# A change to a kernel

A Trainium2 kernel in raw Bass. Each change is traced through the code before it is run; then its result is given, and at the end why.

## The inputs

The reference program's inputs, by name, type and shape:

~~~text
x: float32 [12500, 64]
src: int32 [212500]
dst: int32 [212500]
edge_attr_64: float32 [212500, 64]
edge_type_8: int32 [212500]
L0_gnn_W1: float32 [64, 128]
L0_gnn_b1: float32 [128]
L0_gnn_gamma: float32 [128]
L0_gnn_bn_beta: float32 [128]
L0_gnn_W2: float32 [128, 64]
L0_gnn_b2: float32 [64]
L0_gnn_scale: float32 [1]
L1_gnn_W: float32 [64, 128]
L1_gnn_b: float32 [64]
L2_gnn_W: float32 [64, 64]
L2_gnn_c: float32 [1]
L3_gnn_conv_weights: float32 [8, 4, 64, 16]
L3_gnn_attn_l: float32 [8, 4, 16]
L3_gnn_attn_r: float32 [8, 4, 16]
L3_gnn_h_bias: float32 [64]
~~~

## The kernel

This version passes the check below. Parts that the changes do not touch are left out, as marked.

~~~python
from contextlib import ExitStack
import concourse.bass as bass
from concourse import mybir
F32 = mybir.dt.float32
BF16 = mybir.dt.bfloat16
I32 = mybir.dt.int32
ALU = mybir.AluOpType
ACT = mybir.ActivationFunctionType
AX = mybir.AxisListType.X
N, E, D, H = 12500, 212500, 64, 128
RELS, HEADS, DH = 8, 4, 16
P = 128
NP, NB = 125, 100
TILES = 4
W = P * TILES
SLOTS = 4
CHUNKS = SLOTS * -(-E // (SLOTS * W))
EP = CHUNKS * W
# ... lines 19 to 23 left out
EVEN = 112
# ... lines 25 to 30 left out
BLOCKS = -(-N // P)
BT = 8
RUN_BITS = 4
RUN = 1 << RUN_BITS
PARTS = 8
PC = PER // PARTS
NK = -(-(P * PC + BLOCKS * (RUN - 1)) // (P * RUN))
# ... lines 38 to 48 left out
HALVES = 2
# ... lines 50 to 57 left out
def build(nc, x, src, dst, edge_attr, edge_type, w0a, b0a, gamma, beta, w0b, b0b, scale0,
          w1, b1, w2, c2, w3, al3, ar3, b3, out):
    with ExitStack() as whole:
# ... lines 61 to 75 left out
        table1 = dram("table1", (N, D), F32)
# ... lines 77 to 80 left out
        scan0 = dram("scan0", (EP, 2 * D), F32)
        scan1 = dram("scan1", (EP, D), F32)
        scan3 = dram("scan3", (EP, 2 * D), F32)
        max_b = dram("max_b", (D, HALF), F32)
        def sb(name, shape, dt, ctx=whole):
            return ctx.enter_context(nc.sbuf_tensor(name, shape, dt))
        def counter(names, ctx):
            return [nc.alloc_semaphore(name=n) for n in names.split()]
# ... lines 89 to 97 left out
        X = sb("X", [NP, NB, D], F32)
        Hn = sb("Hn", [NP, NB, D], F32)
        T = sb("T", [NP, NB, D], F32)
        eps5 = sb("eps5", [NP, 1], F32)
# ... lines 102 to 114 left out
        def bcs(a, at, width=D):
            return a[:, :, None].broadcast_to([NP, at.stop - at.start, width])
        def nodes(a):
            return a.rearrange("(p b) f -> p b f", p=NP)
# ... lines 119 to 128 left out
        def load_indices(sp, rows, sem):
            by_step = rows.rearrange("(h c p k) -> p h c k", h=HALVES, p=P, k=TILES)
            for q in range(IDX_PIECES):
                at = slice(q * STEPS // IDX_PIECES, (q + 1) * STEPS // IDX_PIECES)
                for h in range(HALVES):
                    sp.dma_start(idx_all[:, h, at, :], by_step[:, h, at, :]).then_inc(sem, 16)
        def mark_row(c):
            return marks_g[bass.ds(c * W, W), :].rearrange("(a n) t -> a n t", a=1).broadcast_to([REL_HEADS, W, 2])
        def stepper(eng, sem):
            count = [0]
            def step(ins):
                count[0] += 1
                ins.then_inc(sem, 1)
                eng.wait_ge(sem, count[0])
            return step
        def layernorm_std(act, small, eps5, var_ready, std_ready, k=1, at=slice(0, NB)):
            act.wait_ge(var_ready, k)
            nc.scalar.activation(small[:, 1, at], small[:, 1, at], ACT.Sqrt, bias=eps5, scale=1.0 / D).then_inc(std_ready, 1)
        def layernorm_relu(dve, step, small, xin, hout, var_ready, std_ready, k=1, at=slice(0, NB)):
# ... lines 148 to 162 stand in the diff
            above_f = sb("above_f", [P, P], F32, ctx)
            bins_f = sb("bins_f", [P, BLOCKS], F32, ctx)
# ... lines 165 to 197 left out
            with nc.Block() as block:
                @block.sync
                def _(sp):
# ... lines 201 to 207 left out
                    for p0, p1 in ((0, EVEN), (EVEN, NP)):
                        sp.dma_start(X[p0:p1, :, :], nodes(x)[p0:p1]).then_inc(got_x, 16)
# ... lines 210 to 269 left out
                def _(dve):
                    chain = nc.alloc_semaphore(name="prep_step")
# ... lines 272 to 330 left out
        with nc.cleanup_on_exit(), ExitStack() as ctx:
# ... lines 332 to 336 left out
            before = sb("before", [NP, NB], F32, ctx)
            small = sb("small0", [NP, 2, NB], F32, ctx)
            gathered = counter("gathered0 gathered1 gathered2 gathered3", ctx)
            named, ran, prev_in, prev_out, normed, put, upto_ready, var_ready, std_ready = counter(
# ... lines 341 to 350 left out
            with nc.Block() as block:
# ... lines 352 to 360 left out
                def _(sp):
                    load_indices(sp, src_g, got_idx)
                    sp.wait_ge(normed, 1)
                    sp.dma_start(nodes(table0), Hn[:, :, :]).then_inc(put, 16)
# ... lines 365 to 369 left out
                    sp.wait_ge(put, 16)
# ... lines 371 to 373 left out
                def _(pool):
                    pool.memset(eps5[:, :], 1e-5).then_inc(consts, 1)
                    pool.wait_ge(consts, 1)
                    pool.iota(node_i[:, :], pattern=[[1, NB]], base=0, channel_multiplier=NB).then_inc(named, 1)
                    for b in range(NB):
                        pool.indirect_dma_start(out=rows_p[:, b, :], out_offset=None,
                                                in_=dst_i.rearrange("(r n) -> r n", n=P),
                                                in_offset=bass.IndirectOffsetOnAxis(ap=row_i[:, b:b + 1], axis=0)).then_inc(gathered[b * 4 // NB], 16)
                    for q in range(4):
                        pool.wait_ge(gathered[q], 16 * NB // 4)
                @block.vector
                def _(dve):
# ... lines 386 to 395 left out
                    for q in range(4):
                        at = slice(q * NB // 4, (q + 1) * NB // 4)
                        dve.wait_ge(gathered[q], 16 * NB // 4)
# ... lines 399 to 431 left out
        dest = sb("dest", [P, PARTS, NK], I32, sorting)
# ... lines 433 to 447 left out
        def slot_free(eng, sem, c, each=1, ago=2):
            if not (isinstance(c, int) and c < ago):
                eng.wait_ge(sem, c * each + (1 - ago) * each)
# ... lines 451 to 455 left out
        def softmax_edges(layer):
# ... lines 457 to 459 left out
            with nc.cleanup_on_exit(), ExitStack() as ctx:
# ... lines 461 to 468 left out
                if rel:
                    v_e = buf("v_e", [P, SLOTS, TILES, HALVES * REL_HEADS])
                    wide = buf("wide", [P, 2, TILES, HALVES * D])
# ... lines 472 to 496 left out
                got_mask, got_edge, got_rows, put, put_top = ([sem(f"{n}{b}") for b in range(SLOTS)] for n in (
# ... lines 498 to 507 left out
                with nc.Block() as block:
                    @block.sync
                    def _(sp):
# ... lines 511 to 515 left out
                        def load(c, b, r):
# ... lines 517 to 531 left out
                            for h in range(HALVES):
                                sp.dma_start(part_b[h * D:(h + 1) * D, b, :],
                                             row(part, c + h * STEPS).broadcast_to([D, W])).then_inc(got_mask[b], 16)
                        written_out(STEPS, (1, load))
                        for b in range(SLOTS):
                            sp.wait_ge(put[b], 32 * (STEPS // SLOTS))
# ... lines 538 to 563 left out
                    def _(dve):
# ... lines 565 to 587 left out
                        def maxima(c, b, r):
# ... lines 589 to 610 left out
                            v.tensor_tensor(ps_ex[:, :], ps_ex[:, :], top[:, q, 1:W + 1], ALU.subtract).then_inc(diffed, 1)
# ... lines 612 to 646 left out
                    def _(pe):
                        def count(c, b, r):
# ... lines 649 to 699 left out
                    def _(act):
# ... lines 701 to 728 left out
                        def store(c, b, r):
                            act.wait_ge(copied, c + 1)
                            act.sem_inc(issue, 1)
                            for h in range(HALVES):
                                act.dma_start(edge_rows(scan_out, c + h * STEPS), out_e[:, b, h, :, :]).then_inc(put[b], 16)
# ... lines 734 to 739 left out
        def mean_edges():
            with nc.cleanup_on_exit(), ExitStack() as ctx:
# ... lines 742 to 755 left out
                junk = buf("junk", [P, 4, BLOCKS + PC])
# ... lines 757 to 771 left out
                got_mask, got_rows, put = ([sem(f"{n}{b}") for b in range(SLOTS)] for n in
# ... lines 773 to 794 left out
                with nc.Block() as block:
                    @block.sync
                    def _(sp):
                        def load(c, b, r):
                            slot_free(sp, summed, c, ago=SLOTS)
                            sp.sem_inc(issue, 1)
                            for h in range(HALVES):
                                sp.dma_start(same_b[h * D:(h + 1) * D, b, :],
                                             row(same, c + h * STEPS).broadcast_to([D, W])).then_inc(got_mask[b], 16)
                        def store(c, b, r):
                            sp.wait_ge(copied, c + 1)
                            sp.sem_inc(issue, 1)
                            for h in range(HALVES):
                                sp.dma_start(edge_rows(scan1, c + h * STEPS), out_e[:, b, h, :, :]).then_inc(put[b], 16)
                        steps(sp, STEPS, (0, load), (3, store))
                        for b in range(SLOTS):
                            sp.wait_ge(put[b], 32 * (STEPS // SLOTS))
# ... lines 812 to 893 left out
                    def _(dve):
# ... lines 895 to 911 left out
                        def divide(g):
                            count = [0]
                            def step(ins):
                                count[0] += 1
                                ins.then_inc(split, 1)
                                dve.wait_ge(split, g * 5 + count[0])
# ... lines 918 to 950 left out
        def hyperbolic_edges(c_col, inv_sqrt_c):
            with nc.cleanup_on_exit(), ExitStack() as ctx:
# ... lines 953 to 983 left out
                got_near, got_rows, put = ([sem(f"{n}{b}") for b in range(SLOTS)] for n in ("got_near", "got_rows", "put"))
# ... lines 985 to 993 left out
                with nc.Block() as block:
                    @block.sync
                    def _(sp):
                        sp.dma_start(block_s[:, :], block_g.rearrange("(a n) -> a n", a=1)).then_inc(got_map, 16)
                        sp.dma_start(goes_on[:, :], goes_g.rearrange("(a n) -> a n", a=1).broadcast_to([P, NT])).then_inc(got_map, 16)
# ... lines 999 to 1063 left out
                    def _(act):
                        a = nc.scalar
                        act.wait_ge(placed, 1)
                        a.activation(ps_place[:, :].rearrange("p (k n) -> p k n", n=P),
                                     place[:, None, :].broadcast_to([P, W // P, P]), ACT.Copy).then_inc(spread, 1)
                        def square(c, b, r):
                            act.wait_ge(apart, c + 1)
                            a.activation(diff[:, :, :], diff[:, :, :], ACT.Square).then_inc(squared, 1)
                        def root(c, b, r):
                            act.wait_ge(spaced, c + 1)
                            a.activation(ratio[:, b % 2, :], ratio[:, b % 2, :], ACT.Sqrt).then_inc(rooted, 1)
# ... lines 1075 to 1084 left out
                        def store(c, b, r):
                            act.wait_ge(ran, c * BT + BT)
                            act.sem_inc(issue_a, 1)
                            act.dma_start(run_g[bass.ds(c * (P * BT), P * BT), :].rearrange("(k n) f -> n k f", k=BT),
                                          run[:, b, :, :]).then_inc(put[b], 16)
                        steps(act, CHB, (2, square), (2, root), (2, weigh), (0, move), (3, store))
                        for b in range(SLOTS):
                            act.wait_ge(put[b], 16 * len(range(b, CHB, SLOTS)))
                    @block.vector
                    def _(dve):
# ... lines 1095 to 1099 left out
                        def chain(sem, c, length):
                            count = [0]
                            def step(ins):
                                count[0] += 1
                                assert count[0] <= length
                                ins.then_inc(sem, 1)
                                dve.wait_ge(sem, c * length + count[0])
# ... lines 1107 to 1130 left out
                        def differ(c, b, r):
# ... lines 1132 to 1136 left out
                            v.tensor_tensor(by_halves(diff[:, :, :]), halves_of(ps_src, D + 1)[:, :, :, 0:D],
                                            by_halves(rows_d[:, b, :, :])[:, :, :, 0:D], ALU.subtract).then_inc(apart, 1)
# ... lines 1139 to 1148 left out
                        def ratios(c, b, r):
                            step = chain(r_step, c, 4)
                            q = ratio[:, b % 2, :]
                            dve.wait_ge(rooted, c + 1)
# ... lines 1153 to 1157 left out
                        def messages(c, b, r):
                            dve.wait_ge(weighed, c + 1)
                            v.tensor_tensor(rows_d[:, b, :, D + 1:ROW2], rows_d[:, b, :, D + 1:ROW2],
                                            weight[:, b % 2, :, None].broadcast_to([P, BT, ACC2]), ALU.mult).then_inc(messaged, 1)
                        def runs(c, b, r):
                            dve.wait_ge(multiplied, c + 1)
                            slot_free(dve, put[b], r, each=16, ago=1)
# ... lines 1165 to 1170 left out
                        steps(dve, CHB, (2, differ), (3, messages), (0, compare), (2, distances), (2, ratios), (3, runs))
        def scatter_runs(pool, sem):
            for g in range(PARTS):
# ... lines 1174 to 1184 stand in the diff
        QUARTERS = 4
        FIFTHS = 5
# ... lines 1187 to 1192 stand in the diff
            def __init__(self, ctx, name, K, M, banks_of=None):
                self.K, self.M = K, M
                self.banks = -(-GROUP * M // 512)
                self.wide = self.banks > 1
                self.n = NB if self.wide else GROUPS
                self.per = 1 if self.wide else GROUP
                if banks_of:
                    self.ps_t, self.ps_y = banks_of.ps_t[0:K, :, :], banks_of.ps_y
                else:
                    self.ps_t = ctx.enter_context(nc.psum_tensor(f"{name}_ps_t", [K, 2, 512], F32))
                    self.ps_y = ctx.enter_context(nc.psum_tensor(f"{name}_ps_y", [NP, 2, 2 if self.wide else 1, 512], F32))
                self.rows_t = sb(f"{name}_rows_t", [K, 2, GROUP, NP], F32, ctx)
                self.turned, self.moved, self.multiplied, self.taken = counter(
                    f"{name}_turned {name}_moved {name}_multiplied {name}_taken", ctx)
            def pe(self, pe, rows, weights, lo=0, hi=None, ring=NB):
                hi = hi or self.n
# ... lines 1209 to 1246 left out
        def finish_softmax():
            with nc.cleanup_on_exit(), ExitStack() as ctx:
                big = sb("big", [P, NB * P], F32, ctx)
                UT = 7680
                ut = sb("ut", [P, UT], F32, ctx)
                G = big[0:NP, :].rearrange("p (b f) -> p b f", b=NB)
                Y = big[:, 0:N]
                small = sb("small2", [NP, 4, NB], F32, ctx)
# ... lines 1255 to 1257 left out
                b2row = sb("b2row", [NP, D], F32, ctx)
# ... lines 1259 to 1263 left out
                gathered = counter("n0_gathered0 n0_gathered1 n0_gathered2 n0_gathered3 n0_gathered4", ctx)
                y_sums = sb("y_sums", [H, GROUPS], F32, ctx)
                got_w, ran, sq_ready, rooted, u_ready, turned, moved, hidden, biased, mean_ready, var_done, \
                    std_in, std_out, scaled, relued, z_ready, z_taken, var_ready, std_ready, normed, put, a_step = counter(
# ... lines 1268 to 1271 left out
                def spare(parts, n, m):
                    at, space[0] = space[0], space[0] + n * m
                    assert space[0] <= UT
                    return ut[0:parts, at:at + n * m].rearrange("p (n m) -> p n m", n=n)
                upto = spare(P, PARTS, BLOCKS)
                padded_i = sb("padded_i", [P, 2, HOT], I32, ctx)
                padded = spare(P, PARTS, BLOCKS)
                begin = spare(P, PARTS, BLOCKS)
                goal = spare(P, PARTS, BLOCKS)
                floor = spare(P, PARTS, BLOCKS + 1)
                shift_r = spare(P, PARTS, BLOCKS + 1)
                dest_f = spare(P, PARTS, NK)
                run_no = sb("run_no", [P, NK], F32, ctx)
                trash_no = sb("trash_no", [P, PARTS], F32, ctx)
                junk = spare(P, 2, BLOCKS + 1)
                tiles_i = sb("tiles_i", [P, BLOCKS], I32, ctx)
                tiles_f = spare(P, 1, BLOCKS)[:, 0, :]
                ends = spare(P, 1, BLOCKS)[:, 0, :]
                hollow = spare(P, 1, BLOCKS)[:, 0, :]
                final_i = sb("final_i", [P, BLOCKS], I32, ctx)
                tile_no = sb("tile_no", [MAP, 2, 16], F32, ctx)
                row_no = sb("row_no", [P, 1], F32, ctx)
                reached = spare(MAP, 16, BLOCKS)
                block_t = sb("block_t", [MAP, 2, 16], F32, ctx)
# ... lines 1296 to 1308 stand in the diff
                        sp.dma_start(w_a[:, :], w0a).then_inc(got_w, 16)
                        sp.dma_start(w_b[:, :], w0b).then_inc(got_w, 16)
                        for j, a in enumerate((b0a, gamma, beta)):
                            sp.dma_start(cols[:, j:j + 1], col(a)).then_inc(got_w, 16)
                        sp.dma_start(b2row[:, :], spread_row(b0b, NP)).then_inc(got_w, 16)
                        sp.dma_start(scale_c[:, :], spread_row(scale0, NP)).then_inc(got_w, 16)
                        sp.wait_ge(laid_out, 1)
                        sp.dma_start(block_g.rearrange("(p i) -> p i", i=16), block_n[:, :]).then_inc(put_map, 16)
                        sp.dma_start(goes_g.rearrange("(p i) -> p i", i=16), goes_t[:, :]).then_inc(put_map, 16)
                        sp.dma_start(final_g.rearrange("(b n) -> n b", n=P), final_i[:, :],
                                     allow_slow_non_contiguous=True).then_inc(put_map, 16)
# ... lines 1320 to 1327 stand in the diff
                                  allow_small_or_imprecise_dtypes=True).then_inc(named, 1)
                        pool.iota(tile_no[:, 1, :], pattern=[[1, 16]], base=-1, channel_multiplier=16,
                                  allow_small_or_imprecise_dtypes=True).then_inc(named, 1)
                        pool.iota(row_no[:, :], pattern=[[1, 1]], base=0, channel_multiplier=1,
                                  allow_small_or_imprecise_dtypes=True).then_inc(named, 1)
                        pool.iota(run_no[:, :], pattern=[[P, NK]], base=0, channel_multiplier=1,
# ... lines 1334 to 1350 stand in the diff
                        dve.wait_ge(prefixed, 1)
                        step(v.tensor_scalar(padded_i[:, :, :], ps_y[:, :, 0:HOT], float(RUN - 1), None, ALU.add))
# ... lines 1353 to 1357 left out
                        step(v.tensor_tensor(begin[:, :, :], upto[:, :, :], padded[:, :, :], ALU.subtract))
                        step(v.tensor_tensor(begin[:, 1:PARTS, :], begin[:, 1:PARTS, :],
                                             upto[:, 0:PARTS - 1, last:BLOCKS].broadcast_to([P, PARTS - 1, BLOCKS]), ALU.subtract))
                        step(v.tensor_tensor(flat_b(base), ps_before[:, :, 0:HOT], flat_b(begin), ALU.add))
                        step(v.reduce_sum(ends[:, :], padded[:, :, :].rearrange("p g b -> p b g"), AX))
                        step(v.tensor_scalar(tiles_i[:, :], ends[:, :], float(P - 1), None, ALU.add))
                        step(v.tensor_scalar(tiles_i[:, :], tiles_i[:, :], 7, None, ALU.logical_shift_right))
                        step(v.tensor_copy(tiles_f[:, :], tiles_i[:, :]))
                        step(v.tensor_tensor_scan(out=ends[:, :], data0=tiles_f[:, :], data1=tiles_f[:, :], initial=0.0,
# ... lines 1367 to 1377 left out
                        step(v.tensor_scalar(floor[:, :, 0:BLOCKS], begin[:, :, :], 1.0 / RUN, None, ALU.mult))
                        step(v.tensor_tensor(floor[:, :, BLOCKS:BLOCKS + 1], begin[:, :, last:BLOCKS], padded[:, :, last:BLOCKS], ALU.add))
                        step(v.tensor_scalar(floor[:, :, BLOCKS:BLOCKS + 1], floor[:, :, BLOCKS:BLOCKS + 1], 1.0 / RUN, None, ALU.mult))
                        per = PARTS // 2
# ... lines 1382 to 1384 left out
                        step(v.tensor_scalar(hollow[:, :], ends[:, :], -1.0, float(NT + 1), ALU.mult, ALU.add))
                        step(v.tensor_tensor(hollow[:, :], hollow[:, :], tiles_f[:, :], ALU.mult))
                        step(v.scalar_tensor_tensor(hollow[:, :], ends[:, :], -1.0, hollow[:, :], ALU.add, ALU.add))
                        step(v.tensor_scalar(final_i[:, :], hollow[:, :], float(P), row_no[:, :], ALU.mult, ALU.add))
                        for j in range(2):
                            step(v.tensor_tensor(reached[:, :, :], tile_no[:, j, :][:, :, None].broadcast_to([MAP, 16, BLOCKS]),
                                                 ends[0:MAP, None, :].broadcast_to([MAP, 16, BLOCKS]), ALU.is_ge))
                            step(v.reduce_sum(block_t[:, j, :], reached[:, :, :], AX))
# ... lines 1393 to 1414 stand in the diff
                            step(v.tensor_tensor(t, msg, msg, ALU.mult))
                            step(v.reduce_sum(m2[:, at], t, AX))
                            dve.sem_inc(sq_ready, 1)
                            dve.wait_ge(rooted, q + 1)
                            step(v.tensor_scalar(m2[:, at], m2[:, at], 1e-12, None, ALU.max))
                            step(v.reciprocal(inv[:, at], m2[:, at]))
                            step(v.tensor_tensor(inv[:, at], inv[:, at], f2[:, at], ALU.mult))
                            step(v.tensor_scalar(inv[:, at], inv[:, at], scale_c[:, :], None, ALU.mult))
# ... lines 1423 to 1448 stand in the diff
                        for t in range(2):
                            nc.tensor.matmul(ps_before[:, t, 0:HOT], above_b[:, :], count_b[:, t, :], start=True, stop=True)
                            mm = nc.tensor.matmul(ps_y[:, t, 0:HOT], ones_p[:, :], count_b[:, t, :], start=True, stop=True)
                        mm.then_inc(prefixed, 1)
# ... lines 1453 to 1460 stand in the diff
                                    mm = nc.tensor.transpose(ps_t[:, g % 2, k * NP:(k + 1) * NP], T[:, g * GROUP + k, :],
                                                             ident[0:NP, 0:NP])
                                mm.then_inc(turned, 1)
                            if g >= 1:
                                h = g - 1
                                pe.wait_ge(moved, h + 1)
                                if h >= 2:
# ... lines 1468 to 1474 stand in the diff
                            for z in range(z0, z1):
                                mm = nc.tensor.matmul(ps_z[:, g % 2, (z - z0) * D:(z - z0 + 1) * D],
                                                      Y[:, z * NP:(z + 1) * NP], w_b[:, :], start=True, stop=True)
                            mm.then_inc(z_ready, 1)
# ... lines 1479 to 1490 stand in the diff
                                h = g - 1
                                act.wait_ge(hidden, h + 1)
# ... lines 1493 to 1495 left out
                        for h in range(2):
                            a.activation(ut[:, 0:N // 2], Y[:, h * N // 2:(h + 1) * N // 2], ACT.Square, bias=cols[:, 3:4],
                                         accum_out=cols[:, 4 + 3 * h:5 + 3 * h]).then_inc(var_done, 1)
                            act.wait_ge(var_done, h + 1)
                        a.activation(cols[:, 7:8], cols[:, 7:8], ACT.Identity, bias=eps_h[:, :], scale=1.0 / N).then_inc(var_done, 1)
                        act.wait_ge(var_done, 3)
# ... lines 1502 to 1512 stand in the diff
            step(v.tensor_scalar(yc, y, -0.9, 0.9, ALU.max, ALU.min))
            dve.sem_inc(sem_in, 1)
# ... lines 1515 to 1521 left out
            step(v.tensor_tensor(l1, l1, l2, ALU.subtract))
            step(v.tensor_scalar(l1, l1, 0.5, None, ALU.mult))
            step(v.tensor_scalar(q, q, 0.03, None, ALU.is_lt))
            step(v.tensor_tensor(out_f, out_f, l1, ALU.subtract))
# ... lines 1526 to 1529 left out
        def logarithms(act, sem_in, sem_out, k, s, at=slice(0, NB)):
# ... lines 1531 to 1533 left out
        def norms(dve, step, src_rows, out_n, sem_in, sem_out, k, at=slice(0, NB)):
# ... lines 1535 to 1544 left out
        def finish_mean():
            with nc.cleanup_on_exit(), ExitStack() as ctx:
# ... lines 1547 to 1553 left out
                table_p = sb("table2_s", [P, NB, ROW2], F32, ctx)
                table = table_p[0:NP, :, :]
# ... lines 1556 to 1558 left out
                gathered = counter("n1_gathered0 n1_gathered1 n1_gathered2 n1_gathered3 n1_gathered4", ctx)
                got_w, ran, agg_ready, w_turned, w_moved, var_ready, std_ready, ask_root, root, ask_tanh, \
                    tanhed, ask_log, logged, p_ready, put, tabled, c_ready, c_root, scattered = counter(
# ... lines 1562 to 1564 left out
                EACH = GROUPS // FIFTHS
                halves = [slice(h * NB // 2, (h + 1) * NB // 2) for h in range(2)]
                with nc.Block() as block:
                    @block.sync
                    def _(sp):
# ... lines 1570 to 1573 left out
                        for h, at in enumerate(halves):
                            sp.wait_ge(tabled, h + 1)
                            sp.dma_start(nodes(table2[0:N, :])[:, at, :], table[:, at, :]).then_inc(put, 16)
# ... lines 1577 to 1583 stand in the diff
                        pool.wait_ge(scattered, 16 * PARTS * NK)
                    @block.tensor
                    def _(pe):
# ... lines 1587 to 1589 left out
                        for q in range(FIFTHS + 1):
                            if q < FIFTHS:
# ... lines 1592 to 1597 left out
                    def _(act):
# ... lines 1599 to 1602 left out
                        a.activation(c_cols[:, 1:2], c_cols[:, 0:1], ACT.Sqrt).then_inc(c_root, 1)
                        def roots(k, tile):
                            act.wait_ge(ask_root, k)
                            a.activation(tile, tile, ACT.Sqrt).then_inc(root, 1)
# ... lines 1607 to 1634 left out
                    def _(dve):
# ... lines 1636 to 1648 left out
                        def aggregate(q):
                            at, here = fifth(q), fifth(q % 2)
                            step(v.tensor_copy(G[:, here, D:2 * D], Hn[:, at, :]))
                            dve.wait_ge(gathered[q], 16 * FIFTH)
# ... lines 1653 to 1686 left out
                        for h, at in enumerate(halves):
                            q, g = table[:, at, 0:D], table[:, at, D + 2:ROW2]
                            f1, f2, t1, n1, k_ = s1[:, at], s2[:, at], tmp[:, at], tn[:, at], k1[:, at]
# ... lines 1690 to 1696 left out
                            dve.wait_ge(tanhed, FIFTHS + h + 1)
# ... lines 1698 to 1713 left out
        def finish_hyperbolic():
            with nc.cleanup_on_exit(), ExitStack() as ctx:
# ... lines 1716 to 1726 left out
                got_w, ran, var_ready, std_ready, ask_root, root, ask_tanh, tanhed, ask_exp, exped, h_ready, got_final = counter(
                    "n2_got_w n2_ran n2_var_ready n2_std_ready n2_ask_root n2_root n2_ask_tanh n2_tanhed "
                    "n2_ask_exp n2_exped n2_h n2_got_final", ctx)
                put = counter("n2_put0 n2_put1 n2_put2 n2_put3", ctx)
                put_v, copied, got_idx = counter("n2_putv n2_copied n2_got_idx", ctx)
                EACH = NB // QUARTERS
                den, fac, tmp, zn, th, nf = (s[:, j, :] for j in range(4, 10))
                with nc.Block() as block:
                    @block.sync
                    def _(sp):
# ... lines 1737 to 1744 left out
                        for g in range(NB):
                            sp.wait_ge(copied, g + 1)
                            sp.dma_start(t3s[:, g, :], rows_o[:, g % DEEP, :, :].rearrange("p r f -> p (r f)")).then_inc(put[g % DEEP], 16)
                        for b in range(DEEP):
                            sp.wait_ge(put[b], 16 * NB // DEEP)
# ... lines 1750 to 1768 left out
                    def _(act):
                        a = nc.scalar
                        def power(q):
                            act.wait_ge(ask_exp, q + 1)
                            a.activation(T[:, quarter(q), :], T[:, quarter(q), :], ACT.Exp).then_inc(exped, 1)
                        def length(q):
                            act.wait_ge(ask_root, q + 1)
                            a.activation(zn[:, quarter(q)], zn[:, quarter(q)], ACT.Sqrt).then_inc(root, 1)
# ... lines 1777 to 1781 left out
                        def take(g):
                            act.wait_ge(lin3.multiplied, g + 1)
                            if g >= DEEP:
                                act.wait_ge(put[g % DEEP], 16 * (g // DEEP))
# ... lines 1786 to 1793 left out
                        for q in range(QUARTERS):
                            for g in range(q * EACH, (q + 1) * EACH):
                                at, rest = divmod(g - q * EACH, EACH // len(chain))
# ... lines 1797 to 1803 left out
                    def _(dve):
# ... lines 1805 to 1812 left out
                        for q in range(QUARTERS):
# ... lines 1814 to 1816 left out
                            f1, f2, t1, n1 = fac[:, at], nf[:, at], tmp[:, at], zn[:, at]
# ... lines 1818 to 1838 left out
        def finish_relational():
            with nc.cleanup_on_exit(), ExitStack() as ctx:
                G_p = sb("G3", [P, NB, 2 * D], F32, ctx)
                G = G_p[0:NP, :, :]
                b_row = sb("b3_row", [NP, D], F32, ctx)
                gathered = counter("n3_gathered0 n3_gathered1 n3_gathered2 n3_gathered3 n3_gathered4", ctx)
                got_w, ran, done, put = counter("n3_got_w n3_ran n3_done n3_put", ctx)
                with nc.Block() as block:
                    @block.sync
                    def _(sp):
                        sp.dma_start(b_row[:, :], spread_row(b3, NP)).then_inc(got_w, 16)
                        for q in range(FIFTHS):
                            sp.wait_ge(done, q + 1)
                            sp.dma_start(nodes(out)[:, fifth(q), :], X[:, fifth(q), :]).then_inc(put, 16)
# ... lines 1853 to 1859 stand in the diff
                    def _(dve):
                        v = nc.vector
                        step = stepper(dve, ran)
                        dve.wait_ge(got_w, 16)
                        step(v.tensor_tensor(X[:, :, :], X[:, :, :], b_row[:, None, :].broadcast_to([NP, NB, D]), ALU.add))
                        for q in range(FIFTHS):
                            at = fifth(q)
                            dve.wait_ge(gathered[q], 16 * FIFTH)
# ... lines 1868 to 1871 left out
                            step(v.tensor_tensor(msg, msg, has_edge[:, at][:, :, None].broadcast_to([NP, FIFTH, D]), ALU.mult))
                            step(v.tensor_tensor(X[:, at, :], X[:, at, :], msg, ALU.add))
# ... lines 1874 to 1901 left out
~~~

## The check

Each version is built for the chip and then run in the instruction-level simulator with its race detector on. The run must end, and the outputs must be finite and agree with the reference within bounds. A version can fail by a data race, a semaphore race, a deadlock, NaN or inf, wrong values, a read of memory that it has not written, or a refusal by the build. The simulator fills memory that was never written with NaN and refuses most reads of bytes that still belong to an earlier tile.

## Change 1, to the kernel above

~~~diff
--- before.py
+++ after.py
@@ -148,15 +148,13 @@
             v = nc.vector
             m, r, xa, ha, ta = small[:, 0, at], small[:, 1, at], xin[:, at, :], hout[:, at, :], T[:, at, :]
             step(v.reduce_sum(m, xa, AX))
-            step(v.tensor_scalar(m, m, 1.0 / D, None, ALU.mult))
-            step(v.tensor_tensor(ha, xa, bcs(m, at), ALU.subtract))
+            step(v.scalar_tensor_tensor(ha, bcs(m, at), -1.0 / D, xa, ALU.mult, ALU.add))
             step(v.tensor_tensor(ta, ha, ha, ALU.mult))
             step(v.reduce_sum(r, ta, AX))
             dve.sem_inc(var_ready, 1)
             dve.wait_ge(std_ready, k)
             step(v.reciprocal(r, r))
-            step(v.tensor_tensor(ha, ha, bcs(r, at), ALU.mult))
-            step(v.tensor_scalar(ha, ha, 0.0, None, ALU.max))
+            step(v.scalar_tensor_tensor(ha, ha, 0.0, bcs(r, at), ALU.max, ALU.mult))
         with nc.cleanup_on_exit(), ExitStack() as ctx:
             zeros = sb("zeros", [P, TILES * ROW2], F32, ctx)
             empty = sb("empty", [P, NT], F32, ctx)
@@ -1174,11 +1172,11 @@
                 for k in range(NK):
                     pool.indirect_dma_start(out=perm, out_offset=bass.IndirectOffsetOnAxis(ap=dest[:, g, k:k + 1], axis=0),
                                             in_=in_runs[:, g, k * RUN:(k + 1) * RUN], in_offset=None).then_inc(sem, 16)
-        def gather_last(pool, into, table, sems):
+        def gather_last(pool, into, table, sems, ends):
             for b in range(NB):
                 pool.indirect_dma_start(out=into[:, b, :], out_offset=None, in_=table,
                                         in_offset=bass.IndirectOffsetOnAxis(ap=last_edge[:, b:b + 1], axis=0)) \
-                    .then_inc(sems[b * len(sems) // NB], 16)
+                    .then_inc(sems[sum(b >= end for end in ends)], 16)
         GROUP = 4
         GROUPS = NB // GROUP
         DEEP = 4
@@ -1187,6 +1185,10 @@
         FIFTH = NB // FIFTHS
         def fifth(q):
             return slice(q * FIFTH, (q + 1) * FIFTH)
+        EQUAL = tuple(range(FIFTH, NB + 1, FIFTH))
+        UNEQUAL = (24, 48, 72, 88, 100)
+        def piece(q):
+            return slice(UNEQUAL[q - 1] if q else 0, UNEQUAL[q])
         def quarter(q):
             return slice(q * (NB // QUARTERS), (q + 1) * (NB // QUARTERS))
         class Linear:
@@ -1296,13 +1298,14 @@
                 block_n = sb("block_n", [MAP, 16], I32, ctx)
                 goes_t = sb("goes_t", [MAP, 16], F32, ctx)
                 ps_before = ctx.enter_context(nc.psum_tensor("n0_ps_before", [P, 2, 512], F32))
-                prefixed, named, laid_out, put_map, sent = counter("n0_prefixed n0_named n0_laid_out n0_put_map n0_sent", ctx)
+                prefixed, named, laid_out, put_map, sent, h_squared = counter(
+                    "n0_prefixed n0_named n0_laid_out n0_put_map n0_sent n0_hsquared", ctx)
                 COLS = GROUP * NP
                 def ring(g):
                     return slice(g % DEEP * COLS, (g % DEEP + 1) * COLS)
                 ZG = 8
-                zgroups = [(z, min(z + ZG, (q + 1) * FIFTH)) for q in range(FIFTHS) for z in range(q * FIFTH, (q + 1) * FIFTH, ZG)]
-                PER_FIFTH = len(zgroups) // FIFTHS
+                zgroups = [(z, min(z + ZG, piece(q).stop), q) for q in range(FIFTHS) for z in range(piece(q).start, piece(q).stop, ZG)]
+                pieces_of_groups = {piece(q).start // GROUP: q for q in range(FIFTHS)}
                 with nc.Block() as block:
                     @block.sync
                     def _(sp):
@@ -1320,8 +1323,9 @@
                         sp.wait_ge(put_map, 48)
                         for q in range(FIFTHS):
                             sp.wait_ge(normed, q + 1)
-                            sp.dma_start(nodes(table1)[:, fifth(q), :], Hn[:, fifth(q), :]).then_inc(put, 16)
-                        sp.wait_ge(put, 16 * FIFTHS)
+                            for some in (slice(0, EVEN), slice(EVEN, NP)):
+                                sp.dma_start(nodes(table1)[some, piece(q), :], Hn[some, piece(q), :]).then_inc(put, 16)
+                        sp.wait_ge(put, 32 * FIFTHS)
                     @block.gpsimd
                     def _(pool):
                         pool.iota(tile_no[:, 0, :], pattern=[[1, 16]], base=0, channel_multiplier=16,
@@ -1334,17 +1338,15 @@
                                   allow_small_or_imprecise_dtypes=True).then_inc(named, 1)
                         pool.iota(trash_no[:, :], pattern=[[NK * P, PARTS]], base=TRASH, channel_multiplier=0,
                                   allow_small_or_imprecise_dtypes=True).then_inc(named, 1)
-                        gather_last(pool, big[:, :].rearrange("p (b f) -> p b f", b=NB), scan0, gathered)
+                        gather_last(pool, big[:, :].rearrange("p (b f) -> p b f", b=NB), scan0, gathered, UNEQUAL)
                         for q in range(FIFTHS):
-                            pool.wait_ge(gathered[q], 16 * FIFTH)
+                            pool.wait_ge(gathered[q], 16 * (piece(q).stop - piece(q).start))
                     @block.vector
                     def _(dve):
                         v = nc.vector
                         step = stepper(dve, ran)
                         m2, f2, inv = small[:, 0, :], small[:, 1, :], small[:, 2, :]
                         step(v.memset(eps_h[:, :], 1e-5))
-                        step(v.tensor_tensor(T[:, :, :], Hn[:, :, :], Hn[:, :, :], ALU.mult))
-                        step(v.reduce_sum(f2, T[:, :, :], AX))
                         def flat_b(a):
                             return a[:, :, :].rearrange("p (t j) b -> p t (j b)", t=2)
                         last = BLOCKS - 1
@@ -1393,22 +1395,24 @@
                         step(v.tensor_tensor(goes_t[:, :], block_t[:, 0, :], block_t[:, 1, :], ALU.is_equal))
                         step(v.tensor_scalar(block_n[:, :], block_t[:, 0, :], float(BLOCKS - 1), None, ALU.min))
                         dve.sem_inc(laid_out, 1)
-                        for g in range(PARTS):
-                            for k in range(NK):
-                                if g * NK + k >= 2:
-                                    dve.wait_ge(sent, g * NK + k - 1)
-                                v.scalar_tensor_tensor(junk[:, (g * NK + k) % 2, :], floor[:, g, :], run_no[:, k:k + 1],
+                        def goals(lo, hi):
+                            for at in range(lo, hi):
+                                g, k = divmod(at, NK)
+                                if at >= 2:
+                                    dve.wait_ge(sent, at - 1)
+                                v.scalar_tensor_tensor(junk[:, at % 2, :], floor[:, g, :], run_no[:, k:k + 1],
                                                        ps_before[:, g // per, (g % per) * (BLOCKS + 1):(g % per + 1) * (BLOCKS + 1)],
                                                        ALU.is_le, ALU.mult, accum_out=dest_f[:, g, k:k + 1]).then_inc(sent, 1)
-                        dve.wait_ge(sent, PARTS * NK)
-                        step(v.tensor_tensor(dest[:, :, :], dest_f[:, :, :], run_no[:, None, :].broadcast_to([P, PARTS, NK]), ALU.add))
                         dve.wait_ge(got_w, 16 * 7)
-                        step(v.tensor_tensor(X[:, :, :], X[:, :, :], b2row[:, None, :].broadcast_to([NP, NB, D]), ALU.add))
                         for q in range(FIFTHS):
-                            at = fifth(q)
-                            dve.wait_ge(gathered[q], 16 * FIFTH)
+                            at = piece(q)
+                            count = at.stop - at.start
                             den, msg, t = G[:, at, 0:D], G[:, at, D:P], T[:, at, :]
-                            wide = [NP, FIFTH, D]
+                            wide = [NP, count, D]
+                            step(v.tensor_tensor(X[:, at, :], X[:, at, :], b2row[:, None, :].broadcast_to(wide), ALU.add))
+                            dve.wait_ge(h_squared, q + 1)
+                            step(v.reduce_sum(f2[:, at], t, AX))
+                            dve.wait_ge(gathered[q], 16 * count)
                             step(v.reciprocal(den, den))
                             step(v.tensor_tensor(msg, msg, den, ALU.mult))
                             step(v.scalar_tensor_tensor(msg, msg, 1e-7, has_edge[:, at][:, :, None].broadcast_to(wide), ALU.add, ALU.mult))
@@ -1423,26 +1427,31 @@
                             step(v.tensor_tensor(t, msg, inv[:, at][:, :, None].broadcast_to(wide), ALU.mult))
                             step(v.tensor_tensor(t, t, Hn[:, at, :], ALU.add))
                             dve.sem_inc(u_ready, 1)
+                            if q < 3:
+                                goals(q * NK, (q + 1) * NK)
+                        goals(3 * NK, 5 * NK)
                         dve.wait_ge(biased, GROUPS)
                         mean, var, mult, shift = (cols[:, j:j + 1] for j in range(3, 7))
                         step(v.reduce_sum(mean, y_sums[:, :], AX))
                         step(v.tensor_scalar(mean, mean, -1.0 / N, None, ALU.mult))
                         dve.sem_inc(mean_ready, 1)
+                        goals(5 * NK, PARTS * NK)
+                        dve.wait_ge(sent, PARTS * NK)
+                        step(v.tensor_tensor(dest[:, :, :], dest_f[:, :, :], run_no[:, None, :].broadcast_to([P, PARTS, NK]), ALU.add))
                         dve.wait_ge(std_out, 1)
                         step(v.reciprocal(mult, var))
                         step(v.tensor_tensor(mult, mult, cols[:, 1:2], ALU.mult))
                         step(v.tensor_tensor(shift, mean, mult, ALU.mult))
                         step(v.tensor_tensor(shift, shift, cols[:, 2:3], ALU.add))
                         dve.sem_inc(scaled, 1)
-                        for g, (z0, z1) in enumerate(zgroups):
+                        for g, (z0, z1, q) in enumerate(zgroups):
                             dve.wait_ge(z_ready, g + 1)
                             v.tensor_tensor(X[:, z0:z1, :], X[:, z0:z1, :],
                                             ps_z[:, g % 2, 0:(z1 - z0) * D].rearrange("p (b f) -> p b f", f=D), ALU.add) \
                                 .then_inc(z_taken, 1)
-                            q, rest = divmod(g + 1, PER_FIFTH)
-                            if rest == 0:
+                            if z1 == piece(q).stop:
                                 dve.wait_ge(z_taken, g + 1)
-                                layernorm_relu(dve, step, small, X, Hn, var_ready, std_ready, q, fifth(q - 1))
+                                layernorm_relu(dve, step, small, X, Hn, var_ready, std_ready, q + 1, piece(q))
                                 dve.sem_inc(normed, 1)
                     @block.tensor
                     def _(pe):
@@ -1453,8 +1462,8 @@
                         pe.wait_ge(got_w, 16 * 7)
                         for g in range(GROUPS + 1):
                             if g < GROUPS:
-                                if g % (GROUPS // FIFTHS) == 0:
-                                    pe.wait_ge(u_ready, g * FIFTHS // GROUPS + 1)
+                                if g in pieces_of_groups:
+                                    pe.wait_ge(u_ready, pieces_of_groups[g] + 1)
                                 if g >= 2:
                                     pe.wait_ge(moved, g - 1)
                                 for k in range(GROUP):
@@ -1468,7 +1477,7 @@
                                     pe.wait_ge(biased, h - 1)
                                 nc.tensor.matmul(ps_y[:, h % 2, 0:COLS], w_a[:, :], ut[0:D, ring(h)],
                                                  start=True, stop=True).then_inc(hidden, 1)
-                        for g, (z0, z1) in enumerate(zgroups):
+                        for g, (z0, z1, q) in enumerate(zgroups):
                             pe.wait_ge(relued, g + 1)
                             if g >= 2:
                                 pe.wait_ge(z_taken, g - 1)
@@ -1479,12 +1488,14 @@
                     @block.scalar
                     def _(act):
                         a = nc.scalar
+                        for q in range(FIFTHS):
+                            a.activation(T[:, piece(q), :], Hn[:, piece(q), :], ACT.Square).then_inc(h_squared, 1)
                         for g in range(GROUPS + 1):
                             if g < GROUPS:
-                                if g % (GROUPS // FIFTHS) == 0:
-                                    q = g * FIFTHS // GROUPS
+                                if g in pieces_of_groups:
+                                    q = pieces_of_groups[g]
                                     act.wait_ge(sq_ready, q + 1)
-                                    a.activation(small[:, 0:2, fifth(q)], small[:, 0:2, fifth(q)], ACT.Sqrt).then_inc(rooted, 1)
+                                    a.activation(small[:, 0:2, piece(q)], small[:, 0:2, piece(q)], ACT.Sqrt).then_inc(rooted, 1)
                                 act.wait_ge(turned, g + 1)
                                 a.activation(ut[0:D, ring(g)], ps_t[:, g % 2, 0:COLS], ACT.Copy).then_inc(moved, 1)
                             if g >= 1:
@@ -1502,11 +1513,11 @@
                         a.activation(cols[:, 4:5], cols[:, 4:5], ACT.Sqrt, bias=cols[:, 7:8], scale=1.0 / N).then_inc(std_out, 1)
                         act.wait_ge(scaled, 1)
                         for q in range(FIFTHS + 2):
-                            for z0, z1 in zgroups[q * PER_FIFTH:(q + 1) * PER_FIFTH]:
+                            for z0, z1, _ in (each for each in zgroups if each[2] == q):
                                 a.activation(Y[:, z0 * NP:z1 * NP], Y[:, z0 * NP:z1 * NP], ACT.Relu, bias=cols[:, 6:7],
                                              scale=cols[:, 5:6]).then_inc(relued, 1)
                             if q >= 2:
-                                layernorm_std(act, small, eps5[:, :], var_ready, std_ready, q - 1, fifth(q - 2))
+                                layernorm_std(act, small, eps5[:, :], var_ready, std_ready, q - 1, piece(q - 2))
         def atanh_over(dve, step, sem_in, sem_out, k, y, norm, s, out_f, at=slice(0, NB)):
             v = nc.vector
             yc, l1, l2, q = (s[:, j, at] for j in range(4))
@@ -1577,7 +1588,7 @@
                         sp.wait_ge(put, 32)
                     @block.gpsimd
                     def _(pool):
-                        gather_last(pool, table_p[:, :, 0:D], scan1, gathered)
+                        gather_last(pool, table_p[:, :, 0:D], scan1, gathered, EQUAL)
                         scatter_runs(pool, scattered)
                         for q in range(FIFTHS):
                             pool.wait_ge(gathered[q], 16 * FIFTH)
@@ -1853,7 +1864,7 @@
                         sp.wait_ge(put, 16 * FIFTHS)
                     @block.gpsimd
                     def _(pool):
-                        gather_last(pool, G_p, scan3, gathered)
+                        gather_last(pool, G_p, scan3, gathered, EQUAL)
                         for q in range(FIFTHS):
                             pool.wait_ge(gathered[q], 16 * FIFTH)
                     @block.vector
~~~

### Trace

1. Hunks in order.
   - `layernorm_relu`: two fusions on `small`, `xin`, `hout`.
   - `gather_last`: gains `ends`, which chooses the semaphore.
   - New `EQUAL`, `UNEQUAL`, `piece`.
   - `finish_softmax` counters: adds `h_squared`; `zgroups` become triples; `pieces_of_groups` is new.
   - Sync: `table1` stores split by partition, final wait 32 per piece.
   - Pool: gathers counted by piece.
   - Vector: the squares of `Hn` leave; `goals` cuts the `sent` loop (`junk`, `floor`, `dest_f`, `ps_before`) into parts placed in the piece loop, after it, and after `mean_ready`; the `X` bias add goes per piece.
   - Tensor: waits by piece.
   - Scalar: squares `Hn` into `T`; waits and slices by piece.
   - Mean and relational layers pass `EQUAL`.

2. Layer norm. `m` now holds the sum, and `bcs(m, at) * (-1/D) + xa` is the centred row. Then `max(ha, 0) * r` equals `max(ha * r, 0)`, since `r` is the reciprocal of a square root with `eps5` under it, so positive. Shapes match (`[NP, count, D]`), all operands are in SBUF and start at partition 0. Every op still goes through `step`. The algebra holds.

3. Piece arithmetic. Pieces are 0-24, 24-48, 48-72, 72-88 and 88-100, so counts 24, 24, 24, 16, 12.
   - In `gather_last`, b=23 gives 0, b=24 gives 1, b=88 gives 4, b=99 gives 4; the waits 16*24, ..., 16*12 equal the full totals.
   - `EQUAL` is (20, 40, 60, 80, 100), reproducing the old index.
   - With GROUP 4, `pieces_of_groups` is {0:0, 6:1, 12:2, 18:3, 22:4}; all starts divide by 4.
   - `zgroups` number 3+3+3+2+2 = 13, the last being (96, 100). `z1 == piece(q).stop` fires once per piece at 24, 48, 72, 88, 100.

   The counts agree everywhere they are used.

4. Does moving the square of `Hn` to ScalarE race on `T`? `.then_inc(h_squared, 1)` follows each piece; the vector side does `dve.wait_ge(h_squared, q + 1)` before `reduce_sum(f2[:, at], t, AX)` and before its own writes to `t`. The Trainium skill's PSUM page calls the ScalarE queue strict FIFO, and the five increments come from this one stream. PE reads `T` only after `u_ready`. The late write of `Hn` by layer norm comes after the vector engine has seen `h_squared` 5. The wait on `h_squared` closes this.

5. `small`: `f2[:, at]` and `m2[:, at]` are stepped before `sq_ready`, ScalarE roots `small[:, 0:2, piece(q)]`, and the vector engine waits `rooted` q+1. The increments pair up on both sides.

6. `big` holds both `G` and `Y`. Can `Y` of an early piece overwrite ungathered `G`? Piece 0 ends at group 5, column 24*125 = 3000, while `G` of piece 1 starts at 24*128 = 3072. Later: 88*125 = 11000 against 11264. Each `Y` stays below its piece's end, already consumed before `u_ready`.

7. Stores: two DMAs per piece, each +16, five pieces, 160 = 32*5. Partition halves 0-112 and 112-125 cover NP. Only the total is waited on, after `normed`.

8. `goals` itself. Ranges are 0-14, 14-28, 28-42 (with NK 14: E padded to EP = 416*512 = 212992, which over 128 partitions is 1664 if PER is that quotient, so PC 208 and ceil(28094/2048) = 14), then 42-70, then 70-112. `at` is consecutive, `wait_ge(sent, at - 1)` protects the two `junk` slots across calls, and the final `wait_ge(sent, PARTS * NK)` precedes the read of `dest_f`. Within the vector engine it is sound.

9. Where do its buffers live? `spare` returns `ut[0:parts, at:at + n * m]`, and `floor`, `dest_f` and `junk` are all spares. BLOCKS is ceil(12500/128) = 98. With start s of `space[0]`:
   - `upto`, `padded`, `begin`, `goal`: 784 each, to s+3136;
   - `floor`: 792, to s+3928;
   - `shift_r`: to s+4720;
   - `dest_f`: 8*14 = 112, to s+4832;
   - `junk`: 198, to s+5030;
   - `tiles_f`, `ends`, `hollow`: to s+5324; `reached`: 1568, to s+6892.

   The initial s is left out, but `assert space[0] <= UT` with UT 7680 bounds it at 788.

10. Question: who else writes `ut`? First, ScalarE: `a.activation(ut[0:D, ring(g)], ...)`, columns 0 to 2000, which begins after `u_ready`. The old code finished all goals before that. Now goals overlap it, but they touch only `floor` (from s+3136) upward, so columns 0-2000 are clear. This first overlap is harmless.

11. Second writer: `a.activation(ut[:, 0:N // 2], Y[...], ACT.Square, bias=cols[:, 3:4], accum_out=...)`. N//2 = 6250, on all 128 partitions. For any s up to 788, `floor`, `dest_f` and `junk` end by column 5818, inside 0-6250. Its bias is the mean in `cols[:, 3:4]`, which the vector engine completes immediately before `dve.sem_inc(mean_ready, 1)`.
    - After that increment comes `goals(5 * NK, PARTS * NK)`: 42 instructions reading `floor[:, g, :]` for g = 5, 6, 7 and writing `junk` and `dest_f`; then the read of all `dest_f` into `dest`.
    - The vector engine's next wait on ScalarE is `dve.wait_ge(std_out, 1)`, after these.
    - ScalarE's wait stands in lines left out (1493 to 1495), unchanged by the diff. `mean_ready` is the signal named for it; a wait there for `sent` would have been superfluous in the old order, where `sent` was complete before any `u_ready`.

    So the square may start as soon as the mean is ready, over buffers the vector engine is still using. Nothing printed orders them.

12. Consequence on a schedule: squares of 6250 elements start while 42 goals remain, overwriting `floor` and already finished `dest_f` entries before `tensor_tensor(dest, dest_f, ...)` reads them. A race detector sees unordered write against read, and write against write, on `ut` whatever the timing. Values in `dest` would be wrong as well, but later.

13. The rest. `ps_before` is read by the vector engine while PE writes `ps_y` and `ps_t`; it is its own tensor, and the last read precedes `scaled`, hence any `ps_z`. Deadlock: ScalarE's initial squares need no wait, and the goals before `biased` depend on no other engine, so the chains proceed. Six names fit the six-way unpack of counters. Nothing here fails earlier.

14. Forecast: the fault expected first is the unordered access to `ut` between the variance square on ScalarE and the last goals and the `dest` computation on VectorE. It does not depend on s, and it is open on every schedule. The only residue of doubt is the unseen wait lines. A data race is expected.

Verdict before the run: it fails with a data race (chance of passing: 5 in 100).

### Result

The version failed with a data race.

~~~text
RaceCondition: Single-core race (core 0)
READ(ut) without proper synchronization with prior op WRITE(ut) which is Activation instruction #1732, but this READ is only synchronized with Activation instructions through #1731.
Prior Instruction I-22564 : ACT Activation wait:S[n0_mean]>=1 out=[dt.float32@ut_set:[[7680, 128], [1, 6250]], dt.float32@cols_set+4:[[8, 128], [1, 1]]] in=[dt.float32@big_set:[[12800, 128], [1, 6250]], dt.float32@cols_set+3:[[8, 128], [1, 1]], 1, 0] func=ActivationFunctionType.Square  update:S[n0_var]++1
Current Instruction I-21912 : DVE TensorScalarPtr wait:S[n0_sent]>=69 out=[dt.float32@ut_set+4832:[[7680, 128], [1, 99]], dt.float32@ut_set+4790:[[7680, 128], [1, 1]]] in=[dt.float32@ut_set+3631:[[7680, 128], [1, 99]], dt.float32@run_no_set:[[14, 128], [1, 1]], dt.float32@n0_ps_before_set+611:[[1024, 128], [1, 99]]] op0=AluOpType.is_le reverse0=False op1=AluOpType.mult reverse1=False apply_transpose=False is_tensor_scalar_addr=False is_scalar_tensor_tensor=True is_tensor_tensor_scan=False negate_second_output=False  update:S[n0_sent]++1
~~~

## Trying a fix

Step 11 found it: the Square waiting on `n0_mean` writes `ut` columns 0 to 6249, while goal 70 (`n0_sent` at least 69) reads `floor` at 3631 and writes 4790 and 4832. The repair must put the remaining goals and the `dest` read before `mean_ready`; before the `biased` wait, they still overlap other engines.

~~~diff
--- before.py
+++ after.py
@@ -1430,5 +1430,7 @@
                             if q < 3:
                                 goals(q * NK, (q + 1) * NK)
-                        goals(3 * NK, 5 * NK)
+                        goals(3 * NK, PARTS * NK)
+                        dve.wait_ge(sent, PARTS * NK)
+                        step(v.tensor_tensor(dest[:, :, :], dest_f[:, :, :], run_no[:, None, :].broadcast_to([P, PARTS, NK]), ALU.add))
                         dve.wait_ge(biased, GROUPS)
                         mean, var, mult, shift = (cols[:, j:j + 1] for j in range(3, 7))
@@ -1436,7 +1438,4 @@
                         step(v.tensor_scalar(mean, mean, -1.0 / N, None, ALU.mult))
                         dve.sem_inc(mean_ready, 1)
-                        goals(5 * NK, PARTS * NK)
-                        dve.wait_ge(sent, PARTS * NK)
-                        step(v.tensor_tensor(dest[:, :, :], dest_f[:, :, :], run_no[:, None, :].broadcast_to([P, PARTS, NK]), ALU.add))
                         dve.wait_ge(std_out, 1)
                         step(v.reciprocal(mult, var))
~~~

Every goal and the stepped `dest` read now finish before `mean_ready`, on which the Square waits. The goals beside the `ut[0:D, ring(g)]` copies touch columns 3136 to 5029, and the copies end at 2000. The goals need nothing from ScalarE or TensorE beyond signals already seen, so no new deadlock appears. The count of 112 is unchanged. A later fault hidden by this race remains the chief risk. Chance of passing: 90 in 100.

The patched version passed the check.

The run confirms that this order clears the race and that no later fault shows in the simulator; no chip run was made. It cures the fault, giving up the overlap of the last 42 goals and the `dest` computation with ScalarE's variance work. The try's "must put the remaining goals and the `dest` read before `mean_ready`" is too strong: storage for `floor`, `dest_f` and `junk` outside the Square's columns would also separate them.

## Why change 1 failed

The deciding rule comes from the Trainium skill's big-picture page: engines run in parallel, only semaphores order them, and unsynchronised access to one memory is a real hazard. Before the change, every goal and the `dest` computation finished ahead of the loop over fifths, hence before `mean_ready`. The change placed the last 42 goals and the `dest` computation after `mean_ready`, with nothing to hold the Square back, so a chip could put squares into `floor` and `dest_f` and scatter by wrong indices (not run).

The trace in hindsight. Steps 9 and 11 decided it: the spare layout, and the goals placed after `mean_ready` against the square's columns. The message's offsets fit that layout with s = 0, which settles the start that step 9 could only bound at 788. Step 11 rested on left-out lines for ScalarE's wait; the message shows that it is on `n0_mean`, as supposed. The patched version keeps the layout and step 10's harmless overlap with the `ring(g)` copies, and passed.

To carry over. When work is moved past a signal that lets another engine start, find which shared scratch its operands are carved from and what that engine then reads or writes there; an overlap is a hazard where either side writes. Compare partition and column ranges, not buffer names, since here `floor`, `dest_f` and `junk` were slices of `ut`.
